# A change to a kernel

A Trainium2 kernel in raw Bass. Each change is traced through the code before it is run; then its result is given, and at the end why.

## The inputs

From the reference program:

~~~python
kernel_name = 'mk_vit_tower_d2_tok_img1024_r4_640e9c'
~~~

The reference program's inputs, by name, type and shape:

~~~text
x: float32 [64, 3, 128, 128]
L0_tok_W1: float32 [768, 256]
L0_tok_b1: float32 [256]
L0_tok_W2: float32 [256, 256]
L0_tok_b2: float32 [256]
L0_attn_Wq: float32 [256, 1024]
L0_attn_Wk: float32 [256, 1024]
L0_attn_Wv: float32 [256, 1024]
L0_attn_Wo: float32 [1024, 256]
L0_ffn_sh_gate: float32 [256, 128]
L0_ffn_sh_up: float32 [256, 128]
L0_ffn_sh_down: float32 [128, 256]
L0_ffn_r_gate: float32 [7, 256, 128]
L0_ffn_r_up: float32 [7, 256, 128]
L0_ffn_r_down: float32 [7, 128, 256]
L0_ffn_w_r: float32 [256, 7]
L0_ffn_b_r: float32 [7]
L0_ffn_routing_bias: float32 [7]
L1_attn_wq: float32 [256, 64]
L1_attn_bq: float32 [64]
L1_attn_wqc: float32 [64, 128]
L1_attn_bqc: float32 [128]
L1_attn_wqr: float32 [256, 128]
L1_attn_bqr: float32 [128]
L1_attn_wkv: float32 [256, 64]
L1_attn_bkv: float32 [64]
L1_attn_wkr: float32 [256, 128]
L1_attn_bkr: float32 [128]
L1_attn_wkc: float32 [64, 128]
L1_attn_bkc: float32 [128]
L1_attn_wv: float32 [64, 256]
L1_attn_bv: float32 [256]
L1_attn_wo: float32 [256, 256]
L1_attn_bo: float32 [256]
L1_ffn_router_weight: float32 [16, 256]
L1_ffn_router_bias: float32 [16]
L1_ffn_w_gate: float32 [16, 128, 256]
L1_ffn_w_up: float32 [16, 128, 256]
L1_ffn_w_down: float32 [16, 256, 128]
~~~

## The kernel

This version passes the check below. Parts that the changes do not touch are left out, as marked.

~~~python
import math
from dataclasses import dataclass
from contextlib import ExitStack
import numpy as np
import concourse.bass as bass
from concourse import mybir
F32 = mybir.dt.float32
F32R = mybir.dt.float32r
BF16 = mybir.dt.bfloat16
ALU = mybir.AluOpType
ACT = mybir.ActivationFunctionType
AX = mybir.AxisListType
P = 128
D = 256
KD = D // P
IMAGES = 64
SEQ = 64
TOKENS = IMAGES * SEQ
TILE = 512
# ... lines 20 to 22 left out
IMG_T = TILE // SEQ
# ... lines 24 to 27 left out
HEADS = 16
PAIRS = HEADS // 2
# ... lines 30 to 61 left out
SORTED = (BY_GROUP, BY_EXPERT, BY_EXPERT, BY_GROUP)
# ... lines 63 to 89 left out
def product3(eng, out, lhs, rhs, start=True, stop=True, skip=False):
    terms = ((0, 0), (0, 1), (1, 0))
    for n, (a, b) in enumerate(terms):
        mm = eng.matmul(out, lhs[a], rhs[b], start=start and n == 0, stop=stop and n == len(terms) - 1, skip_group_check=skip)
    return mm
def both_values(nc, two, most):
    _, values = nc.values_load_multi_w_load_instructions(two, engines=(mybir.EngineType.PE,), min_val=0, max_val=most)
    return values
class Core:
    def __init__(self, nc, ctx, dram):
# ... lines 100 to 108 left out
        self.mask = sb(ctx, "mask", [P, SEQ])
# ... lines 110 to 117 left out
    def sb(self, ctx, name, shape, dt=F32):
        return ctx.enter_context(self.nc.sbuf_tensor(name, shape, dt))
    def ps(self, ctx, name, shape):
        return ctx.enter_context(self.nc.psum_tensor(name, shape, F32))
    def sem(self, name):
        if self.early is None:
            return self.ctx.enter_context(self.nc.semaphore(name))
# ... lines 125 to 130 left out
def patch_phase(core, stages, w_qk):
    nc, d = core.nc, core.dram
    with ExitStack() as ctx:
# ... lines 134 to 138 left out
        b1, b2, earlier = sb("b1", [P, KD]), sb("b2", [P, D]), sb("earlier", [P, P])
# ... lines 140 to 210 left out
        def _(dve):
# ... lines 212 to 242 left out
            dve.tensor_copy(core.mask_bf[:].rearrange("p (i k) -> p i k", k=SEQ),
                            core.mask[:].rearrange("p (i k) -> p i k", i=1).broadcast_to([P, IMG_T, SEQ]))
# ... lines 245 to 284 left out
class Norm:
# ... lines 286 to 288 left out
        self.core = core
# ... lines 290 to 300 left out
    def invert(self, dve, blocks):
        cols = slice(*blocks)
        self.inversions += 1
        dve.wait_ge(self.root_done, self.inversions)
        dve.reciprocal(self.core.rstd[:, cols], self.core.var_eps[:, cols]).then_inc(self.inverted, 1)
# ... lines 306 to 335 left out
class Late:
    results: object
    rows: int
# ... lines 339 to 365 left out
        at = step - stage
        i = at if at < self.first_move else at - PAUSE0
        return [i] if 0 <= i < len(self.order) and self.at(i) == at else []
def shared_phase(core, experts, width, top_k, chunks, moves, combine_step, next_w, row_of, weight):
# ... lines 370 to 378 left out
    LOADS, STORES = 4, 2
    with ExitStack() as ctx:
# ... lines 381 to 540 left out
        def _(dve):
# ... lines 542 to 566 left out
            def add_shared(i):
                n, h = own_block(i), i
                dve.wait_ge(down, h + 1)
                rows = core.h[:, n:n + 2, :]
                dve.tensor_tensor(rows, rows, p_y[h % 2][:].rearrange("p (b n) -> p b n", n=D), ALU.add).then_inc(y_added, 1)
# ... lines 572 to 713 left out
        def _(pe):
# ... lines 715 to 720 left out
            def turn_pair(i):
                if plan.is_own[i]:
                    if plan.owns[i] >= CH // 2:
                        pe.wait_ge(xn_done, plan.owns[i] - CH // 2 + 1)
                    rows = [own_rows(own_block(i) + b) for b in range(2)]
                else:
                    x = plan.moves[i]
                    pe.wait_ge(loaded[x % LOADS], 16 * (x // LOADS + 1))
                    rows = [moved[x % LOADS][:, b, :] for b in range(2)]
                if i >= 2:
                    pe.wait_ge(xt_lo, i - 1)
                for k in range(KD):
                    for b in range(2):
                        last = pe.transpose(p_xt[i % 2][:, (2 * k + b) * P:(2 * k + b + 1) * P], rows[b][:, k * P:(k + 1) * P], core.ident[:])
# ... lines 735 to 783 left out
            def count_rows(c):
                chosen = slice(0, width * counts[c])
# ... lines 786 to 829 left out
        self.before = [sum(unit is not None for unit in self.units[:u]) for u in range(len(self.units))]
# ... lines 831 to 841 left out
def sorted_phase(core, experts, chunks, sorting, moves, combine_step, out):
# ... lines 843 to 858 left out
    LOADS, STORES = 4, 2
    with ExitStack() as ctx:
# ... lines 861 to 919 left out
        def _(sp):
# ... lines 921 to 924 left out
            def load(x):
# ... lines 926 to 931 left out
                sp.dma_start(moved[x % LOADS][:, :, 0:sorting[c].width()], d["rows"][c][2 * P * j:2 * P * (j + 1)].rearrange("(b p) n -> p b n", p=P))\
# ... lines 933 to 959 left out
        def _(pool):
# ... lines 961 to 972 left out
            def scatter(c):
                pool.wait_ge(routed, c + 1)
                for n in range(*chunks[c]):
                    for k in range(sorting[c].k):
                        pool.indirect_dma_start(out=d["rows"][c][0:rooms[c] * P],
# ... lines 978 to 1046 left out
        def _(dve):
# ... lines 1048 to 1091 left out
            def routing(c):
# ... lines 1093 to 1117 left out
                pairs = [(slice(0, GROUPS - far), slice(far, GROUPS), pick[far]) for far in range(1, GROUPS)]
# ... lines 1119 to 1222 left out
            def combine(g):
# ... lines 1224 to 1226 left out
                rows = core.h[:, first:first + by.entry, :]
                for k in range(by.k):
                    if k > 0:
                        dve.wait_ge(halfway, rounds[g] + k)
                    if by.members > 1:
                        last = dve.tensor_tensor(rows, rows, got[:, 2 * k:2 * k + 2, :], ALU.add)
                    else:
                        last = dve.scalar_tensor_tensor(rows[:, 0, :], got[:, k, :], weight[:, first, k:k + 1], rows[:, 0, :], ALU.mult, ALU.add)
# ... lines 1235 to 1277 left out
        def _(pe):
# ... lines 1279 to 1285 left out
            def turn_pair(i):
                if flow.is_own[i]:
                    if flow.owns[i] >= CH // 2:
                        pe.wait_ge(xn_done, flow.owns[i] - CH // 2 + 1)
                    rows = [own_rows(own_block(i) + b) for b in range(2)]
                else:
                    x = flow.moves[i]
                    pe.wait_ge(loaded[x % LOADS], 16 * (x // LOADS + 1))
                    rows = [moved[x % LOADS][:, b, :] for b in range(2)]
                if i >= 2:
                    pe.wait_ge(xt_lo, i - 1)
                for k in range(KD):
                    for b in range(2):
                        last = pe.transpose(p_xt[i % 2][:, (2 * k + b) * P:(2 * k + b + 1) * P], rows[b][:, k * P:(k + 1) * P], core.ident[:])
# ... lines 1300 to 1349 left out
            def count_rows(c):
                chosen = slice(0, sorting[c].lists * counts[c])
# ... lines 1352 to 1365 left out
                if flow.hidden(s - 1):
                    turn_hidden(s - 1)
                if flow.hidden(s - 2):
                    down_product(s - 2)
                for c in range(len(chunks)):
                    if s == flow.last_unit[flow.last_own[c]] + (0 if burst[c] > chosen_in[c] else chosen_in[c] + 1):
                        count_rows(c)
class Banks:
    def __init__(self, full, free, order, base=(0, 0), absent=()):
        self.full, self.free, self.order, self.base, self.absent = full, free, order, base, absent
    def before(self, t, place):
        bank = self.order[place]
        same = lambda places: sum(self.order[n] == bank for n in places)
        if is_first(t):
            return self.base[bank] + same(n for n in range(place) if n not in self.absent)
        return t * same(range(len(self.order))) + self.base[bank] + same(range(place)) - same(self.absent)
    def wait_free(self, eng, t, place):
        at_least(eng, self.free[self.order[place]], self.before(t, place))
    def wait_full(self, eng, t, place):
        eng.wait_ge(self.full[self.order[place]], self.before(t, place) + 1)
    def wait_read(self, eng, t, place):
        eng.wait_ge(self.free[self.order[place]], self.before(t, place) + 1)
def row_groups(a):
    return a[:].rearrange("p j i k -> p (j i) k")
def per_row(a):
    return a[:].rearrange("p (r k) -> p r k", k=1).broadcast_to([P, 2 * PAIRS, SEQ])
def flat3(a):
    return a[:].rearrange("p a n -> p (a n)")
PIECE = 1024
def split_pieces(pool, w_in, w, src, pieces, here, done):
    for n in range(pieces):
        if n >= 2:
            pool.wait_ge(done, 2 * n - 2)
        pool.dma_start(w_in[n % 2][:], src[n]).then_inc(here[n % 2], 16)
        if n >= 1:
            split_piece(pool, w_in, w, n - 1, here, done)
    split_piece(pool, w_in, w, pieces - 1, here, done)
def split_piece(pool, w_in, w, n, here, done):
    cols = slice(n * PIECE, (n + 1) * PIECE)
    pool.wait_ge(here[n % 2], 16 * (n // 2) + 16)
    pool.tensor_copy(w[0][:, cols], w_in[n % 2][:]).then_inc(done, 1)
    pool.wait_ge(done, 2 * n + 1)
    pool.tensor_tensor(w[1][:, cols], w_in[n % 2][:], w[0][:, cols].bitcast(F32), ALU.subtract).then_inc(done, 1)
def attention0_phase(core, w_in, w_qk):
    nc, d = core.nc, core.dram
    nb = HB0
    with ExitStack() as ctx:
        sb = lambda n, shape, dt=F32: core.sb(ctx, "a0_" + n, shape, dt)
        sem = lambda n: core.sem("a0_" + n)
        w_vo = [sb("w_hi", [P, 4 * PIECE], F32R), sb("w_lo", [P, 4 * PIECE], F32R)]
        xn = sb("xn", [P, CH, D])
        xt = [sb("xt_hi", [P, KD, TILE], F32R), sb("xt_lo", [P, KD, TILE], F32R)]
        qt, kt, v = sb("qt", [P, nb, TILE]), sb("kt", [P, nb, TILE]), sb("v", [P, CH, QKV0])
        s = [sb(f"s{i}", [P, PAIRS, 2, SEQ]) for i in range(CH)]
        mx, totals = sb("mx", [P, 2 * PAIRS]), [sb(f"total{i}", [P, 2 * PAIRS]) for i in range(CH)]
        pt = sb("pt", [P, PAIRS, P])
        ot = [sb("ot_hi", [P, nb, 2, SEQ], F32R), sb("ot_lo", [P, nb, 2, SEQ], F32R)]
        st = sb("st", [P, CH, DVE_BN])
        e_lo, zero = sb("e_lo", [P, WCOLS], F32R), sb("zero", [P, ROW])
        e_in, e_hi = w_in[0][:, 0:WCOLS], w_in[1][:, 0:WCOLS].bitcast(F32R)
        wr_in = [sb(f"wr_in{i}", [P, KD, n]) for i, n in enumerate((E0, E1))]
        p_s, p_t, p_o, p_j = (core.ps(ctx, "a0_" + n, [P, 2, TILE]) for n in ("S", "T", "O", "J"))
        norm = core.norm
        e_free, e_here, e_split, e_stored, filled, zeroed, r_here, r_hi = (
            sem(n) for n in ("e_free", "e_here", "e_split", "e_stored", "filled", "zeroed", "r_here", "r_hi"))
        blank = [(rows, first, min(first + 8, rows.shape[0] // P)) for rows in d["rows0"] + d["rows"] for first in range(0, rows.shape[0] // P, 8)]
        w_here, w_split = [sem("w_here0"), sem("w_here1")], sem("w_split")
        xn_done, turned, xt_hi, xt_lo, residual = (sem(n) for n in ("xn_done", "turned", "xt_hi_done", "xt_lo_done", "residual"))
        s_mm, masked, max_done, s_out, exp_done, soft, p_done = (sem(n) for n in ("s_mm", "masked", "max", "s_out", "exp", "soft", "p_done"))
        t_mm, pt_out, o_mm, ot_hi, ot_lo, added, stats = (
            sem(n) for n in ("t_mm", "pt_out", "o_mm", "ot_hi_done", "ot_lo_done", "added", "stats"))
        Q = [0, 2, 5, 7, 10, 12, 15, 17]
        K = [n + 1 for n in Q]
        W = [4, 9, 14, 20]
        V = [19] + list(range(21, 28))
        j = Banks([sem("j_full0"), sem("j_full1")], [sem("j_free0"), sem("j_free1")],
                  [n % 2 for n in range(28)], absent=W)
        def tail_before(c):
            bank = j.order[W[c]]
            return j.before(TILES, j.order.index(bank)) + sum(j.order[place] == bank for place in W[:c])
# ... lines 1446 to 1451 stand in the diff
            sp.wait_ge(e_free, 1)
            for e in range(SPLIT_EXPERTS):
                if e > 0:
                    sp.wait_ge(e_split, 2 * e)
                sp.dma_start(e_in, d["we"][e]).then_inc(e_here, 16)
                for part, have in ((0, e_hi), (1, e_lo[:])):
                    sp.wait_ge(e_split, 2 * e + 1 + part)
                    sp.dma_start(d["we_parts"][part, e], have.bitcast(F32)).then_inc(e_stored, 16)
                for rows, first, end in blank[e * len(blank) // SPLIT_EXPERTS:(e + 1) * len(blank) // SPLIT_EXPERTS]:
                    width = rows.shape[1]
                    sp.dma_start(rows[first * P:end * P].rearrange("(b p) n -> p b n", p=P),
                                 zero[:, 0:width].rearrange("p (b n) -> p b n", b=1).broadcast_to([P, end - first, width])).then_inc(filled, 16)
            sp.wait_ge(e_stored, 32 * SPLIT_EXPERTS)
            sp.wait_ge(filled, 16 * len(blank))
        @block.gpsimd
        def _(pool):
            pool.memset(zero[:], 0.0).then_inc(zeroed, 1)
            split_pieces(pool, w_in, w_vo, d["wa0"][4:8], 4, w_here, w_split)
            pool.wait_ge(zeroed, 1)
            pool.wait_ge(w_split, 8)
            pool.nop(nofuse=True).then_inc(e_free, 1)
            def split_expert(e):
                hold(pool, e_here, 16 * e + 16)
                if not is_first(e):
                    hold(pool, e_stored, 32 * e)
                pool.tensor_copy(e_hi, e_in).then_inc(e_split, 1)
                hold(pool, e_split, 2 * e + 1)
                pool.tensor_tensor(e_lo[:], e_in, e_hi.bitcast(F32), ALU.subtract).then_inc(e_split, 1)
            first = core.h[:, 0:CH, :]
            pool.tensor_tensor(first, first, core.xn0[:, :, 0:D], ALU.add).then_inc(residual, 1)
            pool.wait_ge(r_here, 96)
            for i in range(2):
                pool.tensor_copy(core.wr[i][0][:], wr_in[i][:]).then_inc(r_hi, 1)
            pool.wait_ge(r_hi, 2)
            for i in range(2):
                pool.tensor_tensor(core.wr[i][1][:], wr_in[i][:], core.wr[i][0][:].bitcast(F32), ALU.subtract)
            per_tile = SPLIT_EXPERTS // TILES
            for e in range(per_tile):
                split_expert(e)
            with pool.Fori(1, TILES) as t:
                hold(pool, xn_done, t)
                rows = core.h[:, bass.ds(CH * t, CH), :]
                pool.tensor_tensor(rows, rows, xn[:], ALU.add).then_inc(residual, 1)
                for e in range(per_tile):
                    split_expert(per_tile * t + e)
        @block.scalar
        def _(act):
            for i in range(2):
                act.dma_start(wr_in[i][:], d[f"wr{i}"]).then_inc(r_here, 16)
                for n in range(2):
                    act.dma_start(core.bias[i][n][:], d[f"rb{i}"][n].partition_broadcast(P)).then_inc(r_here, 16)
            def projected(t, place, out):
                j.wait_full(act, t, place)
                bank = j.order[place]
                act.copy(out, p_j[:, bank, :]).then_inc(j.free[bank], 1)
            def exp(g, c):
                act.wait_ge(s_out, g + 1)
                act.activation(s[c][:], s[c][:], ACT.Exp, scale=1.0 / math.sqrt(DK0)).then_inc(exp_done, 1)
            def turned_out(g):
                act.wait_ge(t_mm, g + 1)
                act.copy(flat3(pt), flat3(p_t)).then_inc(pt_out, 1)
            def output_high(g):
                act.wait_ge(o_mm, g + 1)
                act.copy(ot[0][:], p_o[:].rearrange("p i (j q) -> p j i q", q=SEQ)).then_inc(ot_hi, 1)
            def body(t, last=False):
                act.wait_ge(turned, t + 1)
                act.copy(flat3(xt[0]), flat3(p_o)).then_inc(xt_hi, 1)
                for b in range(nb):
                    if not is_first(t):
                        (turned_out, output_high)[b % 2](CH * (t - 1) + b // 2)
                    projected(t, Q[b], qt[:, b, :])
                    projected(t, K[b], kt[:, b, :])
                    if b == 1 and not is_first(t):
                        exp(CH * t - 1, CH - 1)
                    if b == 4 and is_first(t):
                        norm.root(act, norm.LATE)
                for c in range(CH):
                    for half in range(2):
                        projected(t, V[2 * c + half], v[:, c, half * TILE:(half + 1) * TILE])
                    if c < CH - 1:
# ... lines 1532 to 1541 left out
        def _(dve):
            def shift(g, c):
                scores = p_s[:].rearrange("p a (r k) -> p (a r) k", k=SEQ)
                masks = core.mask[:].rearrange("p (r k) -> p r k", r=1).broadcast_to([P, 2 * PAIRS, SEQ])
# ... lines 1546 to 1559 left out
            def output_low(g):
                dve.wait_ge(ot_hi, g + 1)
                dve.tensor_tensor(ot[1][:], p_o[:].rearrange("p i (j q) -> p j i q", q=SEQ), ot[0][:].bitcast(F32), ALU.subtract)\
# ... lines 1563 to 1569 left out
                row = core.h[:, bass.ds(CH * (t - 1) + c, 1), :].rearrange("p a n -> p (a n)")
                dve.tensor_tensor(row, row, p_j[:, bank, 0:D], ALU.add).then_inc(j.free[bank], 1)
            def statistics(t):
                row_statistics(dve, core, st, stats, t, CH * t, CH)
            def body(t, last=False):
                dve.wait_ge(xt_hi, t + 1)
                dve.tensor_tensor(flat3(xt[1]), flat3(p_o), flat3(xt[0]).bitcast(F32), ALU.subtract).then_inc(xt_lo, 1)
                if is_first(t):
                    norm.last_tiles(dve, st)
                else:
                    shift(CH * t - 1, 3)
                    softmax(CH * t - 3, 1)
                    output_low(CH * (t - 1))
                    softmax(CH * t - 2, 2)
                    dve.wait_ge(residual, t)
                    add(t, 0)
                    output_low(CH * (t - 1) + 1)
                    softmax(CH * t - 1, 3)
                if not last:
                    hold(dve, residual, t + 1)
                    normalise(dve, core, xn, t + 1).then_inc(xn_done, 1)
                if is_first(t):
                    norm.invert(dve, norm.LATE)
                if not is_first(t):
                    add(t, 1)
                    output_low(CH * (t - 1) + 2)
                    add(t, 2)
                    output_low(CH * (t - 1) + 3)
                g = CH * t
                shift(g, 0)
                if not is_first(t):
                    add(t, 3)
                shift(g + 1, 1)
                softmax(g, 0)
                shift(g + 2, 2)
                if not is_first(t) and not last:
                    bank = j.order[W[3]]
                    hold(dve, j.free[bank], j.before(t, W[3]) + 1)
                    statistics(t - 1)
            looped(dve, TILES, body)
            dve.wait_ge(stats, 3 * (TILES - 2))
            norm.request(dve, norm.EARLY)
            shift(CH * TILES - 1, 3)
            softmax(CH * TILES - 3, 1)
            dve.wait_ge(residual, TILES)
            for c in range(CH):
                output_low(CH * (TILES - 1) + c)
                if c == 0:
                    softmax(CH * TILES - 2, 2)
                    softmax(CH * TILES - 1, 3)
                if c == 1:
                    norm.first_rows(dve)
                if c == 2:
                    bank = j.order[W[3]]
                    dve.wait_ge(j.free[bank], j.before(TILES - 1, W[3]) + 1)
                    statistics(TILES - 2)
                add(TILES, c, tail=True)
        @block.tensor
        def _(pe):
            def queries_keys(t, b):
                for which, place in enumerate((Q[b], K[b])):
                    bank = j.order[place]
                    j.wait_free(pe, t, place)
                    for k in range(KD):
                        at = at_qk(b, which, k)
                        mm = product3(pe, p_j[:, bank, :], [part[:, at:at + P] for part in w_qk], [part[:, k, :] for part in xt],
                                      start=k == 0, stop=k == KD - 1)
                    mm.then_inc(j.full[bank], 1)
            def values_in(t, n):
                c, half = n // 2, n % 2
                bank = j.order[V[n]]
                j.wait_free(pe, t, V[n])
                for k in range(KD):
                    at = at_v(k, half)
                    mm = product3(pe, p_j[:, bank, :], [part[:, k, c * P:(c + 1) * P] for part in xt],
                                  [part[:, at:at + TILE] for part in w_vo], start=k == 0, stop=k == KD - 1)
                mm.then_inc(j.full[bank], 1)
            def scores(t, g, c):
                if c == 0:
                    j.wait_read(pe, t, Q[-1])
# ... lines 1650 to 1663 stand in the diff
                for b in range(PAIRS):
                    mm = pe.transpose(p_t[:, b // 4, (b % 4) * P:(b % 4 + 1) * P],
                                      s[c][:, b].rearrange("p i k -> p (i k)"), core.ident[:])
                mm.then_inc(t_mm, 1)
            def values(t, g, c):
                if c == 0:
                    j.wait_read(pe, t, V[-2])
                    j.wait_read(pe, t, V[-1])
                hold(pe, pt_out, g + 1)
                for b in range(PAIRS):
                    for img in range(2):
                        for head in range(2):
# ... lines 1676 to 1682 stand in the diff
                pe.wait_ge(ot_lo, CH * (t - 1) + c + 1)
                if tail:
                    pe.wait_ge(j.free[bank], tail_before(c))
                else:
                    j.wait_free(pe, t, W[c])
                for b in range(nb):
                    mm = product3(pe, p_j[:, bank, 0:D], [part[:, b].rearrange("p i q -> p (i q)") for part in ot],
                                  [part[:, at_o(b):at_o(b) + D] for part in w_vo], start=b == 0, stop=b == nb - 1)
                mm.then_inc(j.full[bank], 1)
            def body(t, last=False):
                g0 = CH * (t - 1)
                at_least(pe, xn_done, t)
                turn(pe, core, p_o, core.xn0 if is_first(t) else xn).then_inc(turned, 1)
                if not is_first(t):
                    scores(t - 1, g0 + CH - 1, CH - 1)
                    turn_probabilities(g0, 0)
                pe.wait_ge(xt_lo, t + 1)
                for b in range(nb):
                    queries_keys(t, b)
                    if not is_first(t):
                        c = b // 2
                        if b % 2 == 0:
                            values(t - 1, g0 + c, c)
                        elif c < CH - 1:
                            output(t, c)
                            turn_probabilities(g0 + c + 1, c + 1)
                g = CH * t
                if is_first(t):
                    pe.wait_ge(w_split, 8)
                values_in(t, 0)
                scores(t, g, 0)
                if not is_first(t):
                    output(t, CH - 1)
                for c in range(CH):
                    if c > 0:
                        values_in(t, 2 * c)
                    values_in(t, 2 * c + 1)
                    if c < CH - 2:
                        scores(t, g + c + 1, c + 1)
            looped(pe, TILES, body)
            scores(TILES - 1, CH * TILES - 1, CH - 1)
            turn_probabilities(CH * (TILES - 1), 0)
            for c in range(CH):
                g = CH * (TILES - 1) + c
                values(TILES - 1, g, c)
                if c < CH - 1:
                    turn_probabilities(g + 1, c + 1)
                output(TILES, c, tail=True)
def attention1_phase(core, w, late):
    nc, d = core.nc, core.dram
    with ExitStack() as ctx:
        sb = lambda n, shape, dt=F32: core.sb(ctx, "a1_" + n, shape, dt)
        sem = lambda n: core.sem("a1_" + n)
        xn = sb("xn", [P, CH, D])
        xt = [sb("xt_hi", [P, KD, TILE], F32R), sb("xt_lo", [P, KD, TILE], F32R)]
        comp = sb("comp", [P, TILE])
        comps = [sb("comp_hi", [P, IMG_T, 2, SEQ], F32R), sb("comp_lo", [P, IMG_T, 2, SEQ], F32R)]
        comp_twice = comp[:].rearrange("p (i a n) -> p i a n", a=1, n=SEQ).broadcast_to([P, IMG_T, 2, SEQ])
        rope = [sb(f"rope{i}", [P, TILE]) for i in range(4)]
        qt = [sb(f"qt{i}", [P, KD, TILE]) for i in range(2)]
        kz = [sb(f"kz{i}", [P, KD, IMG_T, 2, SEQ]) for i in range(2)]
        vz = [sb(f"vz{i}", [P, IMG_T, PAIRS, 2 * DK1]) for i in range(2)]
        s = [sb(f"s{i}", [P, PAIRS, 2, SEQ]) for i in range(CH)]
        mx, totals = sb("mx", [P, 2 * PAIRS]), [sb(f"total{i}", [P, 2 * PAIRS]) for i in range(CH)]
        pt = sb("pt", [P, PAIRS, P])
        ot = [sb("ot_hi", [P, KD, P], F32R), sb("ot_lo", [P, KD, P], F32R)]
        st = sb("st", [P, CH, DVE_BN])
        cos, sin, head_mask = sb("cos", [P, SEQ]), sb("sin", [P, SEQ]), sb("head_mask", [P, 2])
        bias = sb("bias", [P, 9])
        kc_bias = sb("kc_bias", [P, 2])
        bo = sb("bo", [P, D])
        late_rows = sb("late_rows", [P, late.chunk[1] - late.chunk[0], late.k, D])
        p_s, p_t, p_j = (core.ps(ctx, "a1_" + n, [P, 2, TILE]) for n in ("S", "T", "J"))
        p_o, p_w = (core.ps(ctx, "a1_" + n, [P, TILE]) for n in ("O", "W"))
        norm = core.norm
        c_in, zeros, kc_ready = sem("c_in"), sem("zeros"), sem("kc_bias_done")
        late_in, late_half, late_added = sem("late_in"), sem("late_half"), sem("late_added")
        xn_done, turned, xt_hi, xt_lo, residual = (sem(n) for n in ("xn_done", "turned", "xt_hi_done", "xt_lo_done", "residual"))
        comp_hi, comp_lo, rope_sum, roped = (sem(n) for n in ("comp_hi_done", "comp_lo_done", "rope_sum", "roped"))
        row_tile, max_done, s_out, exp_done, summed, inverse, p_done = (
# ... lines 1763 to 1775 left out
        def _(pool):
# ... lines 1777 to 1780 left out
            def add_bias(t):
                if not is_first(t):
                    hold(pool, xn_done, t)
                rows = core.h[:, bass.ds(CH * t, CH), :]
                pool.tensor_tensor(rows, rows, bo[:].rearrange("p (c n) -> p c n", c=1).broadcast_to([P, CH, D]), ALU.add)\
# ... lines 1786 to 1793 left out
            def late_gather(n):
                for k in range(late.k):
                    pool.indirect_dma_start(out=late_rows[:, n - late.chunk[0], k, :], out_offset=None, in_=late.results,
                                            in_offset=bass.IndirectOffsetOnAxis(ap=late.row_of[:, n, k:k + 1], axis=0),
                                            bounds_check=late.rows - 1, oob_is_err=False).then_inc(late_in, 16)
# ... lines 1799 to 1830 left out
        def _(act):
# ... lines 1832 to 1843 left out
            def queries_keys(n, u):
                by_image = lambda a: a.rearrange("p (i n) -> p i n", n=SEQ)
                act.wait_ge(rope_sum, 2 * n + 2)
                act.activation(qt[u][:, 1, :], rope[0][:], ACT.Gelu)
                for head in range(2):
                    done = act.activation(kz[u][:, 1, :, head, :], by_image(rope[2][:]), ACT.Gelu, scale=head_mask[:, head:head + 1])
                done.then_inc(roped, 1)
                j.wait_full(act, n, QC)
                act.activation(qt[u][:, 0, :], p_j[:, 1, :], ACT.Gelu, bias=bias[:, 5:6]).then_inc(j.free[1], 1)
                j.wait_full(act, n, KC)
                for head in range(2):
                    done = act.activation(kz[u][:, 0, :, head, :], by_image(p_j[:, 0, :]), ACT.Gelu,
                                          scale=head_mask[:, head:head + 1], bias=kc_bias[:, head:head + 1])
                done.then_inc(j.free[0], 1)
            def values_out(n, u):
                for i, place in enumerate(V):
                    bank = j.order[place]
                    j.wait_full(act, n, place)
                    for head in range(2):
                        rows, cols = slice(SEQ * head, SEQ * (head + 1)), slice(head * DK1, (head + 1) * DK1)
                        done = act.copy(vz[u][rows, 2 * i:2 * i + 2, :, cols],
                                        p_j[rows, bank, :].rearrange("p (i j f) -> p i j f", i=2, f=2 * DK1)[:, :, :, cols])
# ... lines 1866 to 1869 left out
            def turned_out(g):
                act.wait_ge(t_mm, g + 1)
                act.copy(flat3(pt), flat3(p_t)).then_inc(pt_out, 1)
# ... lines 1873 to 1919 left out
        def _(dve):
# ... lines 1921 to 1927 left out
            def rotate(n, i):
# ... lines 1929 to 1932 left out
                dve.scalar_tensor_tensor(rope[i][:].rearrange("p (i n) -> p i n", n=SEQ),
                                         p_j[:, bank, :].rearrange("p (i n) -> p i n", n=SEQ), bias[:, 1 + i:2 + i],
                                         table[:].rearrange("p (i n) -> p i n", i=1).broadcast_to([P, IMG_T, SEQ]),
                                         ALU.add, ALU.mult).then_inc(j.free[bank], 1)
            def shift(g, c):
                scores = p_s[:].rearrange("p a (r k) -> p (a r) k", k=SEQ)
# ... lines 1939 to 2033 left out
        def _(pe):
# ... lines 2035 to 2040 left out
            def from_rows(n, i):
# ... lines 2042 to 2046 left out
                for k in range(KD):
                    mm = product3(pe, p_j[:, bank, :], weights(at_x(i, k), P), [part[:, k, :] for part in xt],
                                  start=k == 0, stop=k == KD - 1)
                mm.then_inc(j.full[bank], 1)
# ... lines 2051 to 2056 left out
            def values_in(n):
                for half, place in enumerate(V):
                    bank = j.order[place]
                    j.wait_free(pe, n, place)
                    for i in range(2):
                        twice = [part[:, 2 * half + i].rearrange("p a n -> p (a n)") for part in comps]
                        mm = product3(pe, p_j[:, bank, i * D:(i + 1) * D], twice, weights(at_v, D))
                    mm.then_inc(j.full[bank], 1)
            def scores(n, u, g, c):
# ... lines 2066 to 2069 left out
                for bank in range(2):
                    pe.matmul(p_s[:, bank, :], core.ident_bf[:], core.mask_bf[:], start=True, stop=False, skip_group_check=True)
                for q in range(4):
                    rows, bank = slice(32 * q, 32 * q + 32), q % 2
                    if q >= 2:
                        pe.wait_ge(row_tile, 4 * g + q - 1)
                    for b in range(KD):
                        for i in range(2):
                            img, at = 2 * c + i, (scored(b, q) % 4) * P
                            mm = pe.matmul(p_s[SEQ * i:SEQ * (i + 1), bank, at:at + P], qt[u][rows, b, img * SEQ:(img + 1) * SEQ],
                                           kz[u][rows, b, img].rearrange("p a k -> p (a k)"), start=False, stop=True, skip_group_check=True)
                    mm.then_inc(row_tile, 1)
            def turn_probabilities(g, c):
                pe.wait_ge(p_done, g + 1)
                for b in range(PAIRS):
                    mm = pe.transpose(p_t[:, b // 4, (b % 4) * P:(b % 4 + 1) * P],
                                      s[c][:, b].rearrange("p i k -> p (i k)"), core.ident[:])
                mm.then_inc(t_mm, 1)
            def values(t, u, g, c):
# ... lines 2089 to 2092 left out
                for b in range(KD):
                    for i in range(2):
                        for q in range(4):
                            mm = pe.matmul(p_o[32 * q:32 * q + 32, b * P + i * SEQ:b * P + (i + 1) * SEQ],
                                           vz[u][:, 2 * c + i, 4 * b + q, :], pt[:, scored(b, q), i * SEQ:(i + 1) * SEQ],
                                           start=True, stop=True)
                mm.then_inc(o_mm, 1)
            def output(g):
                at_least(pe, added, g)
                pe.wait_ge(ot_lo, g + 1)
                for b in range(KD):
                    mm = product3(pe, p_w[:, 0:D], [part[:, b] for part in ot],
                                  weights(at_o(b), D), start=b == 0, stop=b == KD - 1)
                mm.then_inc(w_mm, 1)
# ... lines 2107 to 2161 left out
def swap_halves(w):
    half = w.shape[-1] // 2
    return np.concatenate([w[..., half:], w[..., :half]], axis=-1)
def rope_tables():
    inv = (1.0 / np.float32(10000.0) ** (np.arange(0, P, 2, dtype=np.float32) / np.float32(P))).astype(np.float32)
    freqs = np.arange(SEQ, dtype=np.float32)[:, None] * inv[None, :]
# ... lines 2168 to 2195 left out
        core = Core(nc, ctx, dram)
# ... lines 2197 to 2212 left out
def kernel(**inputs):
# ... lines 2214 to 2239 left out
    at = np.arange(SEQ)
# ... lines 2241 to 2243 left out
    dram = {k[3:]: nc.dram_tensor(k, v.shape, F32, kind="ExternalInput").ap() for k, v in arrays.items()}
    dram["we_parts"] = nc.dram_tensor("we_parts", (2, SPLIT_EXPERTS, P, WCOLS), F32).ap()
    rooms = [most_blocks((high - low) * P, 2, E0 - 1) * P for low, high in CHUNKS0]
    dram["rows0"] = [nc.dram_tensor(f"rows0_{c}", (rows, D), F32).ap() for c, rows in enumerate(rooms)]
    dram["results0"] = [nc.dram_tensor(f"results0_{c}", (rows, D), F32).ap() for c, rows in enumerate(rooms)]
    rooms = [by.rooms(chunk) * P for by, chunk in zip(SORTED, CHUNKS)]
    dram["rows"] = [nc.dram_tensor(f"rows{c}", (rows, SORTED[c].width()), F32).ap() for c, rows in enumerate(rooms)]
    dram["results"] = [nc.dram_tensor(f"results{c}", (rows, D), F32).ap() for c, rows in enumerate(rooms)]
# ... lines 2252 to 2254 left out
    return r.results[0]["out_h"].reshape(IMAGES, SEQ, D)
~~~

## The check

Each version is built for the chip and then run in the instruction-level simulator with its race detector on. The run must end, and the outputs must be finite and agree with the reference within bounds. A version can fail by a data race, a semaphore race, a deadlock, NaN or inf, wrong values, a read of memory that it has not written, or a refusal by the build. The simulator fills memory that was never written with NaN and refuses most reads of bytes that still belong to an earlier tile.

## Change 1, to the kernel above

~~~diff
--- before.py
+++ after.py
@@ -1446,6 +1446,7 @@
         at_qk = lambda b, which, k: ((b * 2 + which) * KD + k) * P
         at_v = lambda k, half: k * QKV0 + half * TILE
         at_o = lambda b: 2 * PIECE + b * D
+        half_of = lambda b, head: (b + head) % 2
         block = ctx.enter_context(nc.Block())
         @block.sync
         def _(sp):
@@ -1650,14 +1651,15 @@
                     j.wait_read(pe, t, K[-1])
                 if not is_first(g):
                     hold(pe, masked, g)
-                for turn_of in range(2):
-                    for n in range(8):
-                        for bank in range(2):
-                            head = (bank + turn_of) % 2
-                            b, img = 4 * bank + n // 2, 2 * c + n % 2
-                            rows, cols = slice(64 * head, 64 * head + 64), slice(img * SEQ, (img + 1) * SEQ)
-                            mm = pe.matmul(p_s[rows, bank, n * SEQ:(n + 1) * SEQ], qt[rows, b, cols], kt[rows, b, cols],
-                                           start=True, stop=True)
+                for two in range(PAIRS // 2):
+                    for i in range(2):
+                        cols = slice((2 * c + i) * SEQ, (2 * c + i + 1) * SEQ)
+                        for head in range(2):
+                            rows = slice(64 * head, 64 * head + 64)
+                            for b in (2 * two, 2 * two + 1):
+                                half, n = half_of(b, head), 2 * two + i
+                                mm = pe.matmul(p_s[64 * half:64 * half + 64, head, n * SEQ:(n + 1) * SEQ], qt[rows, b, cols], kt[rows, b, cols],
+                                               start=True, stop=True)
                 mm.then_inc(s_mm, 1)
             def turn_probabilities(g, c):
                 pe.wait_ge(p_done, g + 1)
@@ -1676,7 +1678,7 @@
                             rows = slice(64 * img, 64 * img + 64)
                             mm = pe.matmul(p_o[64 * head:64 * head + 64, img, b * SEQ:(b + 1) * SEQ],
                                            v[rows, c, (2 * b + head) * DK0:(2 * b + head + 1) * DK0],
-                                           pt[rows, b, head * SEQ:(head + 1) * SEQ], start=True, stop=True)
+                                           pt[rows, 4 * head + b // 2, half_of(b, head) * SEQ:(half_of(b, head) + 1) * SEQ], start=True, stop=True)
                 mm.then_inc(o_mm, 1)
             def output(t, c, tail=False):
                 bank = j.order[W[c]]
~~~

### Trace

1. Hunks in order.
   - Hunk 1 adds `half_of = lambda b, head: (b + head) % 2`, a Python helper.
   - Hunk 2 rewrites the loops of `scores`. It touches PSUM `p_s` (two banks) and the reads of `qt` and `kt`. The waits before it and `mm.then_inc(s_mm, 1)` after it stand.
   - Hunk 3 changes the index of `pt` in the moving operand of `values`. The output `p_o` and the stationary operand `v` stand.

2. Names. `half_of` is set before `block`, in the function that encloses both closures. In `scores`, `half`, `n`, `two`, `i`, `head` and `b` are locals. `scores` takes `c` as a Python integer, so every slice is static. No name is read unset.

3. Old placement in `scores`. Bank is b // 4, the slot is n = 2(b % 4) + img parity, and the partitions are 64·head. As the flat columns of `s[c]` ([P, PAIRS, 2, SEQ]), pair b at image i lies at [64·head + q, b, i, k].

4. New placement. The output is `p_s[64 * half:64 * half + 64, head, n * SEQ:(n + 1) * SEQ]` with n = 2·two + i and two = b // 2.
   - First trip: two=0, i=0, head=0, b=0 gives half 0, bank 0, n 0. Then b=1 gives half 1, bank 0, n 0. With head 1, b=0 gives half 1, bank 1, n 0, and b=1 gives half 0, bank 1, n 0.
   - Middle: two=2, i=1, head=1, b=5 gives half 0, bank 1, n 5, columns 320 to 383.
   - Last: two=3, i=1, head=1, b=7 gives half 0, bank 1, n 7, columns 448 to 511, the end of the bank.
   
   Is every cell written once? For fixed (head, two, i) the two b values are consecutive, so their halves are 0 and 1. Over 2 heads, 4 twos and 2 images this gives 16 column blocks of both halves, 32 matmuls as before (2·8·2 = 32). All of `p_s` is covered, with no overlap and no unwritten cell for `shift` to read.

5. Does the right data meet? Each matmul multiplies `qt[rows, b, cols]` by `kt[rows, b, cols]`, with rows 64·head and image 2c + i. Both operands use the same rows, b and image, as before. The output is query by key, 64 by 64.

6. Following the scores to `values`. Bank·4 + n // 2 = 4·head + b // 2 is the new pair index in `s[c]`, and n % 2 = i is the image. The transpose of `s[c][:, x]` puts (i k) on partitions and writes columns x·P + partition, into bank x // 4. `turned_out` copies flat, so `pt[(i k), 4*head + b//2, half*64 + q]` holds head `head` of pair b. The new read is `pt[rows, 4 * head + b // 2, half_of(b, head) * SEQ:...]`, the same cell. Check b=5, head=1: pair slot 6, half 0, columns 0 to 63. The middle trip of step 4 gives bank 1, n 5, slot 4 + 2 = 6, half 0. They agree. For b=7, head=1: slot 7, half 0, again equal. The image rows `64 * img` are unchanged.

7. Does anything between assume partitions mean heads? `shift` views the scores as `(a r) k` and broadcasts `core.mask[:]` over r, so the mask depends only on partition and key. Rows in one partition half now mix heads, but the query q stays at partition mod 64. Are the two mask halves equal? In the old layout the halves were two heads, and the second attention phase builds `mask_bf` from the same mask and uses its halves for two images. A mask over query and key positions serves both. The lines that fill it and the body of `softmax` are left out; the printed `mx` and `totals` are [P, 2·PAIRS], one per row of each partition, which does not care what the row is called. `exp` uses one scale for the whole tile. No head-specific constant is printed.

8. PSUM bank conflicts on TensorE. The Trainium skill, "PSUM — Partial Sum Buffer", states that different column tiles may use one bank at once on disjoint partitions, while different row tiles may not. The operands start at row 64·head, so the row tile is `head`. The output bank is also `head`. Row tile 0 writes only bank 0 and row tile 1 only bank 1 throughout. The old two-turn order kept row tiles apart by alternating banks and swapped them once; the new order never swaps. Inside a bank, consecutive writes at b and b+1 use column tiles 0 and 64, in disjoint quadrants. Consecutive use across heads, such as b=1 head 0 (half 1) then b=0 head 1 (half 1), shares a column half but not a bank. The question of a collision closes.

9. Accumulate flags. Each matmul has `start=True, stop=True`, clears bits of its bank and two quadrants, and overwrites. No group stays open in `p_s`, so clearing a neighbour's bits loses no partial sum; data are not cleared.

10. Operand legality. `qt` and `kt` slices start together at partition 0 or 64, and the output starts at 0 or 64. The off-diagonal tile positions (0,64) and (64,0) are new in `scores`, but each matches the operands' start partitions, which is what the Trainium skill's "TensorE: Matmul & The Clock Gate" asks. Each output is 64 fp32 columns inside one bank. In `values`, `v` and `pt` both start at 64·img, and img is the bank of `p_o`, untouched.

11. Synchronisation. `s_mm` rises once on the last matmul issued; that same page says matmuls complete in program order, so one increment covers the 32. `hold(pe, masked, g)` still guards the whole of `p_s`, which both versions rewrite in full. At c = 0 the `wait_read` calls for Q[-1] = 17 and K[-1] = 18 precede every read, and those are the last copies ScalarE issues into `qt` and `kt`. In `values`, `hold(pe, pt_out, g + 1)` waits for the whole flat copy, so the new `pt` slots are ready even at b=0, head=1, slot 4. Overwriting `pt` stays behind `t_mm`, which follows `values` on the same queue.

12. Weighing. The riskiest access is the permuted `pt` read; index `4 * head + b // 2` with `half_of(b, head)` mirrors the write at bank `head`, `n = 2 * two + i`. The bank rule holds because bank equals row tile. The remaining doubt is the left-out softmax and mask lines. The forecast is that the version ends with matching outputs.

Verdict before the run: it passes the check (chance of passing: 93 in 100).

### Result

The version passed the check. It also gave the right result on a Trainium2 chip.

## Why change 1 passed

A near version failed with a data race:

~~~text
PsumBankConflict: PSUM bank conflict (core 0): PE WRITE(a0_S) and the earlier PE WRITE(a0_S) both use PSUM bank 0, partitions 64-95, and nothing orders them: the earlier instruction is PE instruction #604 and engine PE is only synchronized with PE instructions through #584. PSUM collision: two Tensor Engine matmuls from different row tiles (stationary operands at SBUF partitions 0 and 64, tiling mode 64x64) write the same PSUM bank quadrant (partitions 64-127 and 64-127) without ordering. The PE array runs different row tiles of one tiling mode concurrently; on trn2 this is NRT error 1004 (PSUM_COLLISION) at 4 or more fp32 columns per matmul and silently wrong sums at 1-2 columns.
[cut]
~~~

From that version to this one:

~~~diff
--- before.py
+++ after.py
@@ -1652,15 +1652,13 @@
                 if not is_first(g):
                     hold(pe, masked, g)
-                for turn_of in range(2):
-                    for two in range(2):
-                        for i in range(2):
-                            img = 2 * c + i
-                            for bank in range(2):
-                                head = (bank + turn_of) % 2
-                                rows, cols = slice(64 * head, 64 * head + 64), slice(img * SEQ, (img + 1) * SEQ)
-                                for b in (4 * bank + 2 * two, 4 * bank + 2 * two + 1):
-                                    half, n = half_of(b, head), 2 * (b % 4) + i
-                                    mm = pe.matmul(p_s[64 * half:64 * half + 64, bank, n * SEQ:(n + 1) * SEQ], qt[rows, b, cols], kt[rows, b, cols],
-                                                   start=True, stop=True)
+                for two in range(PAIRS // 2):
+                    for i in range(2):
+                        cols = slice((2 * c + i) * SEQ, (2 * c + i + 1) * SEQ)
+                        for head in range(2):
+                            rows = slice(64 * head, 64 * head + 64)
+                            for b in (2 * two, 2 * two + 1):
+                                half, n = half_of(b, head), 2 * two + i
+                                mm = pe.matmul(p_s[64 * half:64 * half + 64, head, n * SEQ:(n + 1) * SEQ], qt[rows, b, cols], kt[rows, b, cols],
+                                               start=True, stop=True)
                 mm.then_inc(s_mm, 1)
             def turn_probabilities(g, c):
@@ -1681,5 +1679,5 @@
                             mm = pe.matmul(p_o[64 * head:64 * head + 64, img, b * SEQ:(b + 1) * SEQ],
                                            v[rows, c, (2 * b + head) * DK0:(2 * b + head + 1) * DK0],
-                                           pt[rows, b, half_of(b, head) * SEQ:(half_of(b, head) + 1) * SEQ], start=True, stop=True)
+                                           pt[rows, 4 * head + b // 2, half_of(b, head) * SEQ:(half_of(b, head) + 1) * SEQ], start=True, stop=True)
                 mm.then_inc(o_mm, 1)
             def output(t, c, tail=False):
~~~

The fragile place is which row tile writes which bank of `p_s`. The rule, from the Trainium skill's page on PSUM and repeated by the message: two TensorE writes from different row tiles of one tiling mode must not meet in one bank and 32-partition quadrant unordered.

The row tile is set by `rows = slice(64 * head, 64 * head + 64)`. In this version the output is `p_s[64 * half:64 * half + 64, head, ...]`, so the bank equals the row tile: head 0 writes only bank 0, and head 1 only bank 1. `half` may then put either head on either partition half.

The near version wrote bank b // 4 with `head = (bank + turn_of) % 2`, so bank 0 took head 0 in the first turn and head 1 in the second. With `half_of(b, head)`, odd b of head 0 and even b of head 1 both land on partitions 64-127. The message shows this: operands at partitions 0 and 64, bank 0, "64-127 and 64-127". The pair is likely b=3, head 0, followed by b=0, head 1.

The original kernel also swapped heads between banks, but its output partitions were `rows` themselves, so row tiles kept to disjoint quadrants.

Values stay right because `pt[rows, 4 * head + b // 2, ...]` reads the slot that the new bank and n give.

The trace in hindsight. Step 8 decided it: bank equals row tile, which is the line that the near version lacked.

Step 8 also says that the old order "kept row tiles apart by alternating banks". That is not enough: bank 0 passes from head 0 to head 1 at the swap, and the output slice `rows`, 0-63 against 64-127, separates them.

Step 7 says "the second attention phase builds `mask_bf`". It is built in `patch_phase`; the printed lines of `attention1_phase` only read it.

Step 7 also rested on left-out lines for the mask fill and `softmax`. The simulator pass and the correct chip result settle that doubt for these inputs.

To carry over. When matmuls are re-placed in PSUM, list for each one the tiling mode, the row tile (the operands' start partition), bank and output quadrants, and check that no two row tiles of one tiling mode share a bank and quadrant without ordering. Then check that the later reader's index follows the new placement.
